# A change to a kernel

A Trainium2 kernel in Tile for eight cores. Each change is traced through the code before it is run; then its result is given, and at the end why.

## The inputs

From the reference program:

~~~python
kernel_name = 'mk_hybrid_d1_jaxref_r8_1a0be8'
~~~

The reference program's inputs, by name, type and shape, before any split over the cores:

~~~text
L0_attn_a_x: bfloat16 [8, 512, 128]
L0_attn_a_w_qkv: bfloat16 [384, 128]
L0_attn_a_w_gated: bfloat16 [128, 128]
L0_attn_a_w_proj: bfloat16 [128, 128]
L0_attn_a_gn_weight: bfloat16 [128]
L0_attn_a_gn_bias: bfloat16 [128]
L0_attn_b_log_dt: bfloat16 [128, 1]
L0_attn_b_log_A_real: bfloat16 [128, 16]
L0_attn_b_A_imag: bfloat16 [128, 16]
L0_attn_b_B: bfloat16 [128, 16, 2]
L0_attn_b_C: bfloat16 [128, 16, 2]
L0_attn_b_D: bfloat16 [128]
L0_ffn_router_w: bfloat16 [128, 4]
L0_ffn_router_b: bfloat16 [4]
L0_ffn_w1: bfloat16 [4, 128, 512]
L0_ffn_w3: bfloat16 [4, 128, 512]
L0_ffn_w2: bfloat16 [4, 512, 128]
~~~

## The kernel

This version passes the check below.

~~~python
import numpy as np
import ml_dtypes
import concourse.bass as bass
import concourse.tile as tile
from concourse import mybir
DT = mybir.dt
F32 = DT.float32
BF = DT.bfloat16
HF = DT.float16
ACT = mybir.ActivationFunctionType
ALU = mybir.AluOpType
AX = mybir.AxisListType
GROUPS = [list(range(8))]
def input_shard_spec():
    return {"L0_attn_a_x": (("core_a", "core_b", "hbm"), None, None)}
def _tables():
    T, NH, D = 512, 16, 8
    t = np.arange(T, dtype=np.float64)
    half = np.arange(0, D, 2, dtype=np.float64)
    inv = 1.0 / 10000.0 ** (half / D)
    fr = np.repeat(t[:, None] * inv[None], 2, axis=-1)
    sv = (half + 0.4 * D) / (1.4 * D)
    sc = np.repeat(sv[None] ** ((t - T // 2) / 512.0)[:, None], 2, axis=-1)
    cos, sin = np.cos(fr), np.sin(fr)
    gam = 1.0 - 2.0 ** (-5.0 - np.arange(NH))
    dec = gam[:, None] ** (t - 256.0)[None]
    out = np.zeros((128, 4, T))
    for h in range(NH):
        s = slice(8 * h, 8 * h + 8)
        out[s, 0] = (cos / sc).T / dec[h][None]
        out[s, 1] = (sin / sc).T / dec[h][None]
        out[s, 2] = (cos * sc).T * dec[h][None] * D ** -0.5
        out[s, 3] = (sin * sc).T * dec[h][None] * D ** -0.5
    return out.astype(np.float16)
def _consts_bf():
    c = np.zeros((128, 448))
    c[:, 0:128] = np.eye(128)
    for o in range(0, 128, 2):
        c[o + 1, 128 + o] = -1.0
        c[o, 128 + o + 1] = 1.0
    p = np.arange(128)
    c[:, 256:288] = np.arange(32)[None] >= (p % 32)[:, None]
    c[:, 288:320] = (np.arange(32)[None] // 8) == ((p % 32) // 8)[:, None]
    for m in range(128):
        c[m // 16 * 16 + m % 8 * 2 + m // 8 % 2, 320 + m] = 1.0
    return c.astype(ml_dtypes.bfloat16)
def _rep():
    c = np.zeros((128, 4, 4, 32), dtype=np.float16)
    for r in range(4):
        for s in range(32):
            c[32 * r + s, r, :, s] = 1.0
    return c.reshape(128, 4, 128)
def _consts_f32():
    c = np.zeros((128, 152), dtype=np.float32)
    p = np.arange(128)
    for j in range(4):
        c[:, j] = (p // 8) % 4 == j
    c[:, 4:8] = -0.5
    c[:, 8:136] = ((p[:, None] // 8) == (p[None] // 8)) / 8.0
    c[:, 136:152] = np.e
    return c
class _Op:
    __slots__ = ("alts", "deps", "acq", "due", "at", "n", "grp", "send")
class _Plan:
    def __init__(self, banks):
        self.ops = []
        self.banks = {k: list(v) for k, v in banks.items()}
        self.grps = {}
    def op(self, eng, dur, fn, deps=(), acq=None, rel=None, due=None, at=0.0, grp=None, send=False):
        o = _Op()
        o.alts = eng if isinstance(eng, list) else [(eng, dur, fn, rel)]
        o.deps = [d if isinstance(d, tuple) else (d, 0.0) for d in deps if d is not None]
        o.acq, o.due, o.at, o.n, o.send = acq, due, at, len(self.ops), send
        o.grp = None
        if len(o.alts) > 1:
            o.grp = self.grps.setdefault(grp if grp is not None else ("op", o.n), len(self.grps))
        self.ops.append(o)
        return o
    def run(self, order, choice):
        held = {}
        assert sorted(order) == list(range(len(self.ops)))
        for n in order:
            o = self.ops[n]
            eng, _, fn, rel = o.alts[choice[o.grp] if o.grp is not None else 0]
            if o.acq:
                held[o.acq] = self.banks[o.acq[0]].pop(0)
            if fn is not None:
                fn(*([held[o.acq]] if o.acq else []))
            if rel:
                self.banks[rel[0]].append(held.pop(rel))
ORDER = [
    111, 66, 0, 156, 21, 83, 67, 1, 35, 68, 157, 69, 22, 158, 23, 112, 159, 24, 70, 113, 160, 71, 25, 72, 114,
    2, 161, 73, 115, 96, 74, 84, 75, 97, 3, 26, 116, 77, 4, 27, 76, 78, 43, 5, 52, 79, 44, 6, 45, 53, 80, 28,
    46, 85, 29, 36, 47, 117, 37, 57, 7, 30, 38, 32, 58, 31, 8, 81, 39, 40, 90, 9, 33, 50, 118, 10, 34, 162,
    41, 51, 11, 59, 42, 16, 163, 60, 91, 147, 54, 119, 48, 20, 148, 120, 174, 49, 164, 12, 121, 175, 165, 55,
    13, 166, 61, 129, 82, 180, 167, 18, 168, 169, 56, 92, 181, 14, 123, 98, 93, 170, 94, 62, 99, 130, 171,
    192, 63, 86, 193, 122, 100, 102, 87, 64, 124, 172, 19, 103, 186, 88, 104, 17, 65, 173, 105, 141, 125, 106,
    89, 187, 126, 176, 95, 177, 101, 201, 202, 15, 188, 203, 107, 178, 189, 182, 204, 108, 127, 183, 205, 184,
    194, 128, 135, 109, 190, 206, 179, 195, 137, 110, 185, 138, 136, 196, 207, 131, 208, 191, 139, 132, 197,
    209, 142, 256, 257, 133, 198, 143, 258, 210, 149, 144, 259, 211, 212, 199, 150, 134, 260, 213, 145, 140,
    214, 200, 261, 146, 151, 262, 215, 263, 152, 216, 264, 217, 366, 153, 367, 225, 154, 265, 232, 368, 226,
    248, 369, 266, 155, 227, 249, 370, 233, 267, 218, 246, 268, 219, 228, 371, 269, 239, 220, 372, 221, 222,
    270, 234, 311, 223, 312, 373, 235, 224, 313, 374, 229, 314, 240, 236, 271, 241, 272, 375, 242, 283, 376,
    315, 273, 237, 377, 284, 274, 378, 230, 316, 379, 275, 247, 317, 276, 295, 231, 277, 318, 380, 278, 289,
    243, 238, 381, 319, 279, 250, 382, 290, 383, 280, 320, 244, 296, 384, 321, 411, 245, 251, 412, 385, 301,
    322, 386, 387, 252, 281, 388, 323, 399, 253, 282, 324, 389, 254, 302, 390, 285, 325, 303, 286, 400, 287,
    326, 304, 393, 327, 391, 305, 394, 297, 392, 328, 288, 329, 291, 255, 330, 298, 356, 292, 331, 332, 293,
    350, 333, 401, 299, 351, 334, 402, 403, 294, 357, 413, 338, 414, 335, 415, 300, 339, 306, 395, 307, 336,
    396, 308, 344, 337, 407, 309, 397, 405, 408, 340, 398, 341, 406, 342, 352, 345, 404, 353, 409, 354, 346,
    343, 347, 310, 348, 358, 359, 410, 360, 416, 349, 417, 355, 361, 418, 362, 419, 363, 364, 420, 365,
]
CHOICE = [
    1, 1, 1, 1, 1, 2, 1, 1, 0, 0, 0, 0, 0, 0, 0, 0, 0, 0, 0, 0, 0, 0, 0, 2, 0, 1, 1, 0, 1, 1, 1, 0, 1, 1, 1,
    0, 0, 0, 2, 1, 2, 0, 0, 1, 0, 1, 0, 0, 2, 0, 0, 0, 0, 1, 0, 0, 0, 0, 0, 0, 0, 1, 1, 0, 2, 0,
]
def kernel(tc, ins, outs):
    with tc.manual_schedule():
        _body(tc, ins, outs)
def _body(tc, ins, outs):
    nc = tc.nc
    V, S, P, PE, SP = nc.vector, nc.scalar, nc.gpsimd, nc.tensor, nc.sync
    out = outs[0]
    x = ins["L0_attn_a_x"]
    tabs_d = nc.inline_tensor(_tables(), name="rope_tabs")
    cbf_d = nc.inline_tensor(_consts_bf(), name="consts_bf")
    ch_d = nc.inline_tensor(np.eye(128, dtype=np.float16), name="ident_h")
    rep_d = nc.inline_tensor(_rep(), name="rep_h")
    cf_d = nc.inline_tensor(_consts_f32(), name="consts_f32")
    with tc.tile_pool(name="sb", bufs=1) as sb, tc.tile_pool(
        name="wk", bufs=8
    ) as wk, tc.tile_pool(name="ps", bufs=1, space=bass.MemoryType.PSUM) as ps:
        bank = lambda b, shape, dt, nm: ps.tile(shape, dt, name=nm, offset=2048 * b)
        x_sb = sb.tile([128, 4, 128], BF, name="x_sb")
        wq_sb = sb.tile([128, 3, 128], BF, name="wq_sb")
        wgp = sb.tile([128, 2, 128], BF, name="wgp")
        tabs = sb.tile([128, 4, 512], HF, name="tabs")
        cb = sb.tile([128, 448], BF, name="cb")
        ih = sb.tile([128, 128], HF, name="ih")
        cf = sb.tile([128, 152], F32, name="cf")
        rep = sb.tile([128, 4, 128], HF, name="rep")
        xr = sb.tile([128, 4, 128], BF, name="xr")
        w1 = sb.tile([128, 4, 512], BF, name="w1")
        w3 = sb.tile([128, 4, 512], BF, name="w3")
        w2 = sb.tile([128, 4, 4, 128], BF, name="w2")
        rw = sb.tile([128, 4], BF, name="rw")
        rb = sb.tile([128, 4], BF, name="rb")
        gnwb = sb.tile([128, 2], BF, name="gnwb")
        ldt = sb.tile([128, 1], BF, name="ldt")
        lar = sb.tile([128, 16], BF, name="lar")
        aim = sb.tile([128, 16], BF, name="aim")
        Bm = sb.tile([128, 16, 2], BF, name="Bm")
        Cm = sb.tile([128, 16, 2], BF, name="Cm")
        Dm = sb.tile([128, 1], BF, name="Dm")
        SP.dma_start(x_sb[:], x[0].rearrange("(p i) c -> p i c", i=4))
        S.dma_start(cb[:], cbf_d[:, :])
        SP.dma_start(wq_sb[:], ins["L0_attn_a_w_qkv"].rearrange("(k o) c -> o k c", k=3))
        S.dma_start(ih[:], ch_d[:, :])
        P.dma_start(ldt[:], ins["L0_attn_b_log_dt"][:, :])
        P.dma_start(lar[:], ins["L0_attn_b_log_A_real"][:, :])
        P.dma_start(aim[:], ins["L0_attn_b_A_imag"][:, :])
        SP.dma_start(wgp[:, 0], ins["L0_attn_a_w_gated"][:, :])
        SP.dma_start(wgp[:, 1], ins["L0_attn_a_w_proj"][:, :])
        SP.dma_start(tabs[:], tabs_d[:, :, :])
        SP.dma_start(cf[:], cf_d[:, :])
        SP.dma_start(rep[:], rep_d[:, :, :])
        SP.dma_start(xr[:], x[0].rearrange("(i p) c -> p i c", i=4))
        SP.dma_start(Bm[:], ins["L0_attn_b_B"][:, :, :])
        SP.dma_start(Cm[:], ins["L0_attn_b_C"][:, :, :])
        SP.dma_start(gnwb[:, 0:1], ins["L0_attn_a_gn_weight"].rearrange("(c o) -> c o", o=1))
        SP.dma_start(gnwb[:, 1:2], ins["L0_attn_a_gn_bias"].rearrange("(c o) -> c o", o=1))
        SP.dma_start(Dm[:], ins["L0_attn_b_D"].rearrange("(c o) -> c o", o=1))
        SP.dma_start(rw[:], ins["L0_ffn_router_w"][:, :])
        SP.dma_start(rb[:], ins["L0_ffn_router_b"].rearrange("(o e) -> o e", o=1).to_broadcast([128, 4]))
        SP.dma_start(w1[:], ins["L0_ffn_w1"].rearrange("e d f -> d e f"))
        SP.dma_start(w3[:], ins["L0_ffn_w3"].rearrange("e d f -> d e f"))
        SP.dma_start(w2[:], ins["L0_ffn_w2"].rearrange("e (p b) d -> p e b d", b=4))
        ident = cb[:, 0:128]
        mask32 = cb[:, 256:288]
        tmask = cb[:, 288:320]
        Vt = sb.tile([128, 4, 128], HF, name="Vt")
        Vb = sb.tile([128, 4, 16, 32], HF, name="Vb")
        Vp = sb.tile([128, 4, 4, 128], HF, name="Vp")
        Qg = sb.tile([128, 4, 512], BF, name="Qg")
        upad = sb.tile([128, 4, 240], HF, name="upad")
        wz = sb.tile([128, 512], BF, name="wz")
        lgs = [sb.tile([128, 8], F32, name="lg%d" % i) for i in range(8)]
        V.memzero(wz[:])
        V.memzero(Vb[:])
        dmy = sb.tile([128, 4], F32, name="dmy")
        S.activation(dmy[:], wz[:, 0:4], ACT.Silu)
        nhalf = sb.tile([128, 4], F32, name="nhalf")
        P.memset(nhalf[:], -0.5)
        euler = sb.tile([128, 16], F32, name="euler")
        P.memset(euler[:], float(np.e))
        S.copy(Qg[:], wz[:].unsqueeze(1).to_broadcast([128, 4, 512]))
        def warm(b, n):
            w_ = bank(b, [128, 512], F32, "warm")
            for _ in range(n):
                PE.matmul(w_[:], wz[:, 0:128], wz[:], start=True, stop=True, skip_group_check=True)
        def ssm_prep():
            f = lambda n, nm: sb.tile([128, n] if isinstance(n, int) else [128] + list(n), F32, name=nm)
            ldf, dtv, laf, are = f(1, "ldf"), f(1, "dtv"), f(16, "laf"), f(16, "are")
            P.tensor_copy(ldf[:], ldt[:])
            P.tensor_tensor(dtv[:], euler[:, 0:1], ldf[:], ALU.pow)
            yield
            P.tensor_copy(laf[:], lar[:])
            P.tensor_tensor(are[:], euler[:], laf[:], ALU.pow)
            yield
            X, X2, W = f((2, 16), "X"), f((2, 16), "X2"), f((4, 16), "W")
            S2, den, rden, hdt = f(16, "S2"), f(16, "den"), f(16, "rden"), f(1, "hdt")
            P.tensor_scalar(X[:, 0], are[:], dtv[:], -0.5, ALU.mult, ALU.mult)
            P.tensor_scalar(X[:, 1], aim[:], dtv[:], 0.5, ALU.mult, ALU.mult)
            P.tensor_mul(X2[:], X[:], X[:])
            yield
            P.tensor_scalar(den[:], X[:, 0], -2.0, 1.0, ALU.mult, ALU.add)
            P.tensor_add(S2[:], X2[:, 0], X2[:, 1])
            P.tensor_add(den[:], den[:], S2[:])
            KT["recip"] = (rden[:], den[:])
            P.tensor_scalar(hdt[:], dtv[:], 0.5, None, ALU.mult)
            P.tensor_scalar(W[:, 0], X[:, 0], -1.0, 1.0, ALU.mult, ALU.add)
            P.tensor_scalar(W[:, 0], W[:, 0], hdt[:], None, ALU.mult)
            P.tensor_scalar(W[:, 1], X[:, 1], hdt[:], None, ALU.mult)
            P.tensor_scalar(W[:, 2], S2[:], -1.0, 1.0, ALU.mult, ALU.add)
            P.tensor_scalar(W[:, 3], X[:, 1], 2.0, None, ALU.mult)
            t1, t2 = f((4, 2, 16), "t1"), f((4, 2, 16), "t2")
            BC = f((1, 2, 16), "BC")
            Y = f((15, 2, 16), "Y")
            slot = lambda a, n, st=1: Y[:, a : a + (n - 1) * st + 1 : st]
            def cmul(o, a, b, n):
                b0 = b[:, 0:1].unsqueeze(1).to_broadcast([128, n, 2, 16])
                b1 = b[:, 1:2].unsqueeze(1).to_broadcast([128, n, 2, 16])
                yield P.tensor_mul(t1[:, 0:n], a, b0)
                yield P.tensor_mul(t2[:, 0:n], a, b1)
                yield P.tensor_sub(o[:, :, 0], t1[:, 0:n, 0], t2[:, 0:n, 1])
                yield P.tensor_add(o[:, :, 1], t1[:, 0:n, 1], t2[:, 0:n, 0])
            for _ in cmul(BC[:], Bm[:].rearrange("p n c -> p c n").unsqueeze(1), Cm[:].rearrange("p n c -> p c n"), 1):
                pass
            yield
            P.tensor_mul(
                Y[:, 0:2].rearrange("p s c n -> p (s c) n"), W[:], rden[:].unsqueeze(1).to_broadcast([128, 4, 16])
            )
            yield
            yield from cmul(slot(3, 1), BC[:], Y[:, 0], 1)
            yield from cmul(slot(2, 2, 2), slot(1, 2, 2), Y[:, 1], 2)
            yield from cmul(slot(5, 3), slot(2, 3), Y[:, 2], 3)
            Zq = Y[:, 3:15].rearrange("p (g s) c n -> p g s c n", s=3)
            u1, u2 = f((2, 2, 16), "u1"), f((2, 2, 16), "u2")
            bb = lambda c: Y[:, 5, c : c + 1].unsqueeze(1).to_broadcast([128, 2, 2, 16])
            yield P.tensor_mul(u1[:], Zq[:, 0:2, 0:2, 0], bb(0))
            yield P.tensor_mul(u2[:], Zq[:, 0:2, 0:2, 1], bb(1))
            P.tensor_sub(Zq[:, 2:4, 0:2, 0], u1[:], u2[:])
            Kt = KT["t"] = f(8, "Kt")
            KT["sum"] = lambda: V.tensor_reduce(
                Kt[:].rearrange("p (g s) -> p g s", s=2), Zq[:, :, 0:2, 0], AX.X, ALU.add
            )
            KT["d"] = lambda: P.tensor_add(Kt[:, 0:1], Kt[:, 0:1], Dm[:])
            yield
        dK = sb.tile([128, 8, 128], HF, name="dK")
        KT = {}
        prep = ssm_prep()
        def pump(n):
            for _ in range(n):
                next(prep, None)
        def ln_a(src, n, nm):
            st = wk.tile([128, n, 6], F32, name="st_" + nm)
            mv = wk.tile([128, n, 2], F32, name="mv_" + nm)
            rs = wk.tile([128, n], F32, name="rs_" + nm)
            for i in range(n):
                V.bn_stats(st[:, i], src(i))
            for i in range(n):
                V.bn_aggr(mv[:, i], st[:, i])
            V.tensor_scalar(rs[:], mv[:, :, 1], 1e-5, None, ALU.add)
            P.tensor_tensor(rs[:], rs[:], nhalf[:, 0:n], ALU.pow)
            return mv, rs
        def norm(eng, o, src, mv, rs, i=0):
            eng.tensor_scalar(o, src, mv[:, i, 0:1], rs[:, i : i + 1], ALU.subtract, ALU.mult)
        T = {}
        f32s = lambda n, nm: [sb.tile([128, 128], F32, name="%s%d" % (nm, i)) for i in range(n)]
        x2s, x2r, x3 = f32s(4, "x2s"), f32s(4, "x2r"), f32s(4, "x3")
        x4s = [sb.tile([128, 128], BF, name="x4s%d" % i) for i in range(4)]
        x4r = [sb.tile([64, 8, 2, 128], BF, name="x4r%d" % i) for i in range(4)]
        warm(7, 8)
        l0 = ln_a(lambda i: x_sb[:, i], 2, "l1a")
        l1 = ln_a(lambda i: x_sb[:, 2 + i], 2, "l1b")
        wTa = bank(0, [128, 512], F32, "wTa")
        PE.matmul(wTa[:, 0:256], wq_sb[:, 0], cb[:, 0:256], start=True, stop=True)
        PE.matmul(wTa[:, 256:512], wq_sb[:, 1], cb[:, 0:256], start=True, stop=True)
        wTb = bank(1, [128, 512], F32, "wTb")
        PE.matmul(wTb[:, 0:128], wq_sb[:, 2], ident, start=True, stop=True)
        PE.matmul(wTb[:, 128:256], wgp[:, 0], ident, start=True, stop=True)
        PE.matmul(wTb[:, 256:384], wgp[:, 1], ident, start=True, stop=True)
        wT = sb.tile([128, 7, 128], BF, name="wT")
        S.copy(wT[:, 0:4], wTa[:].rearrange("p (k c) -> p k c", k=4))
        S.copy(wT[:, 4:7], wTb[:, 0:384].rearrange("p (k c) -> p k c", k=3))
        xn = sb.tile([128, 4, 128], HF, name="xn")
        xnT = sb.tile([128, 512], HF, name="xnT")
        xnTv = xnT[:].rearrange("c (p i) -> c i p", i=4)
        for h, (mv, rs) in enumerate((l0, l1)):
            xT_ps = bank(4 + h, [128, 2, 128], HF, "xT_ps")
            for i in range(2):
                norm(V, xn[:, 2 * h + i], x_sb[:, 2 * h + i], mv, rs, i)
                PE.transpose(xT_ps[:, i], xn[:, 2 * h + i], ih[:])
            S.copy(xnTv[:, 2 * h : 2 * h + 2], xT_ps[:])
        cc_ctx = tc.collective(
            replica_groups=GROUPS, shared_outs=[t[:] for t in x2r] + [t[:] for t in x4r], sems=8
        )
        cc = cc_ctx.__enter__()
        V.memzero(Vp[:])
        V.memzero(upad[:, :, 0:112])
        pump(2)
        for t_ in lgs:
            P.memset(t_[:, 4:8], -3.0e38)
        gnw32 = sb.tile([128, 1], F32, name="gnw32")
        pump(1)
        warm(6, 2)
        pq = {}
        for n, b in enumerate([2, 0, 3]):
            pq[b] = bank(n, [128, 512], F32, "pq%d" % b)
            PE.matmul(pq[b][:], wT[:, b], xnT[:], start=True, stop=True)
        pv = bank(4, [128, 4, 128], F32, "pv")
        for a in range(4):
            PE.matmul(pv[:, a], xnT[:, 128 * a : 128 * a + 128], wT[:, 4], start=True, stop=True)
        pq[1] = bank(3, [128, 512], F32, "pq1")
        PE.matmul(pq[1][:], wT[:, 1], xnT[:], start=True, stop=True)
        pg = bank(5, [128, 512], F32, "pg")
        PE.matmul(pg[:], wT[:, 5], xnT[:], start=True, stop=True)
        kq = sb.tile([128, 512], HF, name="kq")
        kr = sb.tile([128, 512], HF, name="kr")
        qr0 = sb.tile([128, 512], HF, name="qr0")
        gT = sb.tile([128, 512], HF, name="gT")
        qq, qr, ka, kb = (sb.tile([128, 512], BF, name=n) for n in ("qq", "qr", "ka", "kb"))
        kT = sb.tile([128, 512], BF, name="kT")
        qT = sb.tile([128, 512], BF, name="qT")
        S.copy(kq[:], pq[2][:])
        V.tensor_mul(qq[:], pq[0][:], tabs[:, 2])
        S.copy(kr[:], pq[3][:])
        V.tensor_mul(ka[:], kq[:], tabs[:, 0])
        S.copy(Vt[:], pv[:])
        V.tensor_mul(kb[:], kr[:], tabs[:, 1])
        S.copy(qr0[:], pq[1][:])
        V.tensor_add(kT[:], ka[:], kb[:])
        V.tensor_mul(qr[:], qr0[:], tabs[:, 3])
        V.tensor_add(qT[:], qq[:], qr[:])
        ktp = bank(7, [128, 4, 128], BF, "ktp")
        for a in range(4):
            PE.transpose(ktp[:, a], kT[:, 128 * a : 128 * a + 128], ident)
        vr = bank(0, [128, 4, 512], F32, "vr")
        for r in range(4):
            PE.matmul(
                vr[:, r],
                rep[:, r],
                Vt[:].rearrange("p a c -> p (a c)"),
                start=True,
                stop=True,
            )
        ktok = sb.tile([128, 4, 128], BF, name="ktok")
        Kx = sb.tile([128, 16, 4, 32], BF, name="Kx")
        kTc = kT[:].rearrange("p (c t) -> p c t", t=32)
        def vb(copy, j):
            J = slice(32 * j, 32 * j + 32)
            copy(
                Vb[J, :, :, 8 * j : 8 * j + 8],
                vr[J].rearrange("s r (q j d) -> s r q j d", j=4, d=8)[:, :, :, j],
            )
        order = lambda t: t.rearrange("c (u b a) -> c u a b", b=2, a=8)
        toks = lambda t: t.rearrange("c (u a b) -> c u a b", b=2, a=8)
        S.activation(order(gT[:]), toks(pg[:]), ACT.Silu)
        S.copy(ktok[:], ktp[:])
        vb(S.copy, 0)
        vb(S.copy, 1)
        for j in range(4):
            V.tensor_scalar(Kx[:, :, j, :], kTc, cf[:, j : j + 1], None, ALU.mult)
        vb(S.copy, 2)
        vb(S.copy, 3)
        for r in range(1, 4):
            V.tensor_copy(Vp[0 : 32 * r, :, r], Vt[0 : 32 * r])
        for g in range(4):
            P.tensor_copy(Qg[32 * g : 32 * g + 32, g], qT[32 * g : 32 * g + 32, :])
        Pm = sb.tile([128, 4, 16, 32], HF, name="Pm")
        sc = [bank(4 + g, [128, 16, 32], F32, "sc%d" % g) for g in range(4)]
        for c in range(16):
            for g in range(4):
                G = slice(32 * g, 32 * g + 32)
                PE.matmul(
                    sc[g][:, c],
                    Kx[G, c].rearrange("p j s -> p (j s)"),
                    qT[G, 32 * c : 32 * c + 32],
                    start=True,
                    stop=True,
                    skip_group_check=True,
                )
        Sp = bank(0, [128, 4, 4, 32], F32, "Sp")
        for a in range(4):
            for g in range(4):
                G = slice(32 * g, 32 * g + 32)
                PE.matmul(
                    Sp[G, a], ktok[:, a, G], Vp[:, a, :, G], start=(a == 0), stop=False, skip_group_check=True
                )
        for a in range(3):
            for g in range(4):
                G = slice(32 * g, 32 * g + 32)
                PE.matmul(
                    Sp[G, a + 1 : 4].rearrange("p a r v -> p (a r) v"),
                    ktok[:, a, G],
                    Vt[:, a, G].unsqueeze(1).to_broadcast([128, 4 * (3 - a), 32]),
                    start=False,
                    stop=(a == 2),
                    skip_group_check=True,
                )
        sc3 = sb.tile([128, 16, 32], HF, name="sc3")
        mk = mask32.unsqueeze(1).to_broadcast([128, 16, 32])
        V.tensor_mul(Pm[:, 0], sc[0][:], mk)
        S.copy(sc3[:], sc[3][:])
        V.tensor_mul(Pm[:, 1], sc[1][:], mk)
        V.tensor_mul(Pm[:, 2], sc[2][:], mk)
        Tr = sb.tile([128, 16, 32], BF, name="Tr")
        Ts = sb.tile([128, 16, 32], BF, name="Ts")
        S.copy(Tr[:], Sp[:].rearrange("p a r v -> p (a r) v"))
        V.tensor_mul(Pm[:, 3], sc3[:], mk)
        V.tensor_mul(Ts[:], Tr[:], tmask.unsqueeze(1).to_broadcast([128, 16, 32]))
        P.tensor_copy(gnw32[:], gnwb[:, 0:1])
        pump(1)
        V.reciprocal(*KT["recip"])
        pump(5)
        yh = [bank(1 + h, [128, 256], F32, "y%d" % h) for h in range(2)]
        for g0 in (0, 2):
            for c in range(16):
                a, r = c // 4, c % 4
                for g in (g0, g0 + 1):
                    PE.matmul(
                        yh[c // 8][32 * g : 32 * g + 32, 32 * (c % 8) : 32 * (c % 8) + 32],
                        Vb[:, r, 4 * a + g],
                        Pm[:, g, c],
                        start=(c % 8 == 0),
                        stop=False,
                        skip_group_check=True,
                    )
        for c in range(1, 16):
            for g in range(4):
                PE.matmul(
                    yh[c // 8][32 * g : 32 * g + 32, 32 * (c % 8) : 32 * (c % 8) + 32],
                    Ts[:, c],
                    Qg[:, g, 32 * c : 32 * c + 32],
                    start=False,
                    stop=False,
                    skip_group_check=True,
                )
        warm(3, 3)
        st = sb.tile([128, 2, 6], F32, name="gst")
        me = sb.tile([128, 2], F32, name="me")
        for h in range(2):
            V.bn_stats(st[:, h], yh[h][:])
        V.bn_aggr(me[:], st[:].rearrange("p r s -> p (r s)"))
        V.scalar_tensor_tensor(me[:, 1:2], me[:, 0:1], me[:, 0:1], me[:, 1:2], ALU.mult, ALU.add)
        gst = bank(0, [128, 2], F32, "gst_ps")
        PE.matmul(gst[:], cf[:, 8:136], me[:], start=True, stop=True)
        gy = sb.tile([128, 512], HF, name="gy")
        V.tensor_mul(order(gy[:, 0:256]), toks(yh[0][:]), order(gT[:, 0:256]))
        gm = sb.tile([128, 2], F32, name="gm")
        V.tensor_copy(gm[:], gst[:])
        nv = sb.tile([128, 1], F32, name="nv")
        V.scalar_tensor_tensor(nv[:], gm[:, 0:1], gm[:, 0:1], gm[:, 1:2], ALU.mult, ALU.subtract)
        V.tensor_scalar(nv[:], nv[:], -1.0, 1e-5, ALU.mult, ALU.add)
        ga = sb.tile([128, 1], F32, name="ga")
        P.tensor_tensor(ga[:], nv[:], nhalf[:, 0:1], ALU.pow)
        V.tensor_mul(order(gy[:, 256:512]), toks(yh[1][:]), order(gT[:, 256:512]))
        mw = sb.tile([128, 1], F32, name="mw")
        warm(3, 3)
        V.tensor_scalar(mw[:], gm[:, 0:1], gnw32[:], -1.0, ALU.mult, ALU.mult)
        nb = sb.tile([128, 1], F32, name="nb")
        wpa = sb.tile([128, 128], BF, name="wpa")
        wpb = sb.tile([128, 128], BF, name="wpb")
        V.tensor_scalar(wpa[:], wT[:, 6], ga[:], gnw32[:], ALU.mult, ALU.mult)
        V.scalar_tensor_tensor(nb[:], mw[:], ga[:], gnwb[:, 1:2], ALU.mult, ALU.add)
        V.tensor_scalar(wpb[:], wT[:, 6], nb[:], None, ALU.mult)
        x1 = sb.tile([128, 4, 128], F32, name="x1")
        pps = [bank(4 + i, [128, 128], F32, "pp") for i in range(4)]
        for i in range(4):
            PE.matmul(pps[i][:], cb[:, 320:448], xr[:, i], start=True, stop=False)
        gyv = gy[:].rearrange("c (i p) -> c i p", i=4)
        gTv = gT[:].rearrange("c (i p) -> c i p", i=4)
        for i in range(4):
            PE.matmul(pps[i][:], gyv[:, i], wpa[:], start=False, stop=False)
        for i in range(4):
            PE.matmul(pps[i][:], gTv[:, i], wpb[:], start=False, stop=True)
        warm(3, 5)
        pl = _Plan({"tp": [0], "h1": [2, 3], "h3": [4, 5], "op": [1, 6], "ss": [7]})
        op = pl.op
        SLOT = 0.9
        POST = [j in (0, 4) for j in range(8)]
        cnt = [0]
        def mk_(nm, shape, dt):
            cnt[0] += 1
            return sb.tile(shape, dt, name="%s_%d" % (nm, cnt[0]))
        def ln_ops(key, src, deps, o_dt, eng):
            st_ = mk_("st", [128, 6], F32)
            mv_ = mk_("mv", [128, 2], F32)
            rs_ = mk_("rs", [128, 1], F32)
            T[key] = mk_("xn", [128, 128], o_dt)
            a = T["stat", key] = op("DVE", 0.2, lambda: V.bn_stats(st_[:], src), deps)
            a = op("DVE", 0.075, lambda: V.bn_aggr(mv_[:], st_[:]), [a])
            a = op("DVE", 0.07, lambda: V.tensor_scalar(rs_[:], mv_[:, 1:2], 1e-5, None, ALU.add), [a])
            a = op("Pool", 0.51, lambda: P.tensor_tensor(rs_[:], rs_[:], nhalf[:, 0:1], ALU.pow), [a])
            f = lambda E_: lambda: E_.tensor_scalar(
                T[key][:], src, mv_[:, 0:1], rs_[:], ALU.subtract, ALU.mult
            )
            if eng == "psum":
                return op("DVE", 0.32, f(V), [a])
            return op([("DVE", 0.26, f(V), None), ("Pool", 0.76, f(P), None)], 0, None, [a])
        def a_chain(j, xin, dep, eng):
            def transp(b):
                T["tp", j] = bank(b, [128, 128], HF, "mtp")
                PE.transpose(T["tp", j][:], T["xn", j][:], ih[:])
            xT = T["xT", j] = mk_("mxT", [128, 128], HF)
            m8 = mk_("m8", [128, 8], F32)
            ns = mk_("mns", [128, 1], F32)
            th = mk_("mth", [128, 4], F32)
            dg = None if POST[j] else mk_("mdg", [128, 4, 128], HF)
            xg = None if POST[j] else mk_("mxg", [128, 4, 128], HF)
            T["xg", j] = xg
            sel = mk_("msel", [128, 4], F32)
            gt = T["gt", j] = mk_("mgt", [128, 4], F32)
            lg = lgs[j]
            def logits(b):
                lp = T["lp", j] = bank(b, [128, 4], F32, "mlp")
                PE.matmul(lp[:], xT[:], rw[:], start=True, stop=True)
            n = ln_ops(("xn", j), xin, dep, HF, eng)
            t = op("PE", 0.07, transp, [n], acq=("tp", j))
            c = op("ACT", 0.16, lambda: S.copy(xT[:], T["tp", j][:]), [t], rel=("tp", j))
            l = op("PE", 0.06, logits, [c], acq=("tp", ("l", j)))
            m = op("DVE", 0.07, lambda: V.tensor_add(lg[:, 0:4], T["lp", j][:], rb[:]), [l], rel=("tp", ("l", j)))
            m = op("DVE", 0.08, lambda: V.max(m8[:], lg[:]), [m])
            fs = lambda E_: lambda: E_.tensor_scalar(ns[:], m8[:, 0:1], m8[:, 1:2], -0.5, ALU.add, ALU.mult)
            fe = lambda E_: lambda: E_.tensor_scalar(sel[:], lg[:, 0:4], m8[:, 1:2], 0.5, ALU.is_ge, ALU.mult)
            s_ = op([("DVE", 0.13, fs(V), None), ("Pool", 0.23, fs(P), None)], 0, None, [m])
            e = op([("DVE", 0.13, fe(V), None), ("Pool", 0.27, fe(P), None)], 0, None, [m])
            h = op("ACT", 0.19, lambda: S.activation(th[:], lg[:, 0:4], ACT.Tanh, bias=ns[:]), [s_])
            g = op("DVE", 0.07, lambda: V.scalar_tensor_tensor(gt[:], th[:], 1.0, sel[:], ALU.add, ALU.mult), [h, e])
            if POST[j]:
                return c, g, c
            d = op(
                "Pool",
                1.0,
                lambda: P.tensor_mul(
                    dg[:],
                    ih[:].unsqueeze(1).to_broadcast([128, 4, 128]),
                    gt[:].unsqueeze(2).to_broadcast([128, 4, 128]),
                ),
                [g],
            )
            def xgm(b):
                T["gp", j] = bank(b, [128, 4, 128], F32, "mgp")
                PE.matmul(T["gp", j][:], T["xn", j][:], dg[:], start=True, stop=True)
            q = op("PE", 0.265, xgm, [n, d], acq=("op", ("x", j)))
            x_ = op("ACT", 0.48, lambda: S.copy(xg[:], T["gp", j][:]), [q], rel=("op", ("x", j)))
            return c, g, x_
        def experts(j, xT_op, g_op, xg_op, x_op, xin, xout):
            prev = x_op
            post = POST[j]
            acc = mk_("acc", [128, 128], F32) if post else None
            for e in range(4):
                k = 4 * j + e
                base = k * SLOT
                def f_h(nm, w, src, k=k, e=e):
                    def f(b):
                        T[nm, k] = bank(b, [128, 4, 128], F32, "m" + nm)
                        for q in range(4):
                            PE.matmul(
                                T[nm, k][:, q],
                                w[:, e].rearrange("d (p b) -> d b p", b=4)[:, q],
                                src(),
                                start=True,
                                stop=True,
                            )
                    return f
                xt = lambda: T["xT", j][:]
                xs = xt if post else lambda e=e: T["xg", j][:, e]
                def f_si(k=k):
                    T["s1", k] = wk.tile([128, 4, 128], HF, name="ms1")
                    S.activation(T["s1", k][:], T["h1", k][:], ACT.Silu)
                def f_cp(k=k):
                    T["c3", k] = wk.tile([128, 4, 128], HF, name="mc3")
                    S.copy(T["c3", k][:], T["h3", k][:])
                def f_mu(E_, src, k=k):
                    T["hh", k] = wk.tile([128, 4, 128], BF, name="mhh")
                    E_.tensor_mul(T["hh", k][:], T[src, k][:], T["s1", k][:])
                okey = ("op", k) if post else ("op", ("t", j))
                def f_o(b=None, e=e, okey=okey, k=k):
                    if b is not None:
                        T[okey] = bank(b, [128, 128], F32, "mop")
                    for f in range(4):
                        PE.matmul(
                            T[okey][:],
                            T["hh", k][:, f],
                            w2[:, e, f],
                            start=(f == 0 and (post or e == 0)),
                            stop=(f == 3 and (post or e == 3)),
                        )
                def f_acc(e=e, k=k):
                    V.scalar_tensor_tensor(
                        xout if e == 3 else acc[:],
                        T["op", k][:],
                        T["gt", j][:, e : e + 1],
                        xin if e == 0 else acc[:],
                        ALU.mult,
                        ALU.add,
                    )
                o1 = op("PE", 0.265, f_h("h1", w1, xt), [xT_op], acq=("h1", k), due=base - 0.9)
                si = op("ACT", 0.48, f_si, [o1], rel=("h1", k))
                o3 = op("PE", 0.265, f_h("h3", w3, xs), [xg_op], acq=("h3", k), due=base - 0.3)
                h3 = ("h3", k)
                cp = op([("", 0, None, None), ("ACT", 0.48, f_cp, h3), ("ACT", 0.48, f_cp, h3)], 0, None, [o3], grp=h3)
                mu = op(
                    [
                        ("DVE", 0.6, lambda f=f_mu: f(V, "h3"), h3),
                        ("DVE", 0.34, lambda f=f_mu: f(V, "c3"), None),
                        ("Pool", 1.11, lambda f=f_mu: f(P, "c3"), None),
                    ],
                    0,
                    None,
                    [si, cp],
                    grp=h3,
                )
                if post:
                    oo = op("PE", 0.265, f_o, [mu], acq=okey, due=base + 1.5 * SLOT)
                    prev = op("DVE", 0.26, f_acc, [oo, prev, g_op], rel=okey, due=base + 1.9 * SLOT)
                else:
                    oo = op(
                        "PE", 0.265, f_o, [mu] + ([oo] if e else []), acq=None if e else okey, due=base + 1.5 * SLOT
                    )
            if not post:
                prev = op(
                    "DVE",
                    0.2,
                    lambda: V.tensor_add(xout, T["op", ("t", j)][:], xin),
                    [oo, x_op],
                    rel=("op", ("t", j)),
                    due=base + 1.9 * SLOT,
                )
            return prev
        def send2(j):
            T["inc", j] = cc.remote_dma_broadcast_einops(
                x2r[j][:], x2s[j][:], remote_sem=cc.sems[j], rearrange="R (S a) d -> S (R a) d"
            )
        def send4(i):
            inc = cc.remote_dma_broadcast_einops(
                x4r[i][:], x4s[i][:], remote_sem=cc.sems[4 + i], repeat="R (l b a) d -> S (R a) l b d", sizes={"l": 8, "a": 8}
            )
            cc.wait_inc(cc.sems[4 + i], inc, acquire=[x4r[i][:]])
            SP.dma_start(
                out.rearrange("l (i p b) d -> i p l (b d)", i=4, b=2)[i], x4r[i][:].rearrange("p l b d -> p l (b d)")
            )
        def ssm(i, sent):
            def recv():
                cc.wait_inc(cc.sems[i], T["inc", i], acquire=[x2r[i][:]])
            def transp(b):
                T["stp", i] = bank(b, [128, 128], HF, "stp")
                PE.transpose(T["stp", i][:], T["un", i][:], ih[:])
            def conv(b):
                yp = T["syp", i] = bank(b, [128, 128], F32, "syp")
                for s in range(8):
                    o = 112 - 16 * s
                    PE.matmul(yp[:], upad[:, i, o : o + 128], dK[:, s], start=(s == 0), stop=(s == 7))
            r = op("DVE", 0.0, recv, [(sent, 1.0)])
            n = ln_ops(("un", i), x2r[i][:], [r], HF, "any")
            t = op("PE", 0.07, transp, [n], acq=("ss", ("t", i)))
            c = op("ACT", 0.16, lambda: S.copy(upad[:, i, 112:240], T["stp", i][:]), [t], rel=("ss", ("t", i)))
            y_ = op("PE", 0.52, conv, [c] + dKo, acq=("ss", ("y", i)))
            return op("DVE", 0.2, lambda: V.tensor_add(x3[i][:], T["syp", i][:], x2r[i][:]), [y_], rel=("ss", ("y", i)))
        pr = None
        for d_ in (0.28, 0.28, 0.21, 0.21, 0.34, 0.34, 0.24, 0.24, 0.28, 0.28, 0.28):
            pr = op("Pool", d_, lambda: next(prep, None), [pr])
        ks = op("DVE", 0.2, lambda: KT["sum"](), [pr])
        kd = op("Pool", 0.2, lambda: KT["d"](), [ks])
        dKo = []
        for s in range(8):
            fd = lambda E_, s=s: lambda: E_.tensor_scalar(dK[:, s], ih[:], KT["t"][:, s : s + 1], None, ALU.mult)
            fa = lambda s=s: S.activation(dK[:, s], ih[:], ACT.Copy, scale=KT["t"][:, s : s + 1])
            alts = [("ACT", 0.29, fa, None), ("Pool", 0.57, fd(P), None), ("DVE", 0.17, fd(V), None)]
            dKo.append(op(alts, 0, None, [kd if s == 0 else ks]))
        sents = []
        for j in range(4):
            copy = lambda j=j: S.copy(x1[:, j], pps[j][:])
            if j < 2:
                xT_op, g_op, xg_op = a_chain(j, pps[j][:], [], "psum")
                xo = op("ACT", 0.16, copy, [T["stat", ("xn", j)]])
            else:
                xo = op("ACT", 0.16, copy)
                xT_op, g_op, xg_op = a_chain(j, x1[:, j], [xo], "any")
            fin = experts(j, xT_op, g_op, xg_op, xo, x1[:, j], x2s[j][:])
            sd = op("Pool", 0.1, lambda j=j: send2(j), [fin], send=True)
            sents.append(op("DMA", 0.18, None, [(sd, 0.5)]))
        for i in range(4):
            j = 4 + i
            x3o = ssm(i, sents[i])
            xT_op, g_op, xg_op = a_chain(j, x3[i][:], [x3o], "any")
            fin = experts(j, xT_op, g_op, xg_op, x3o, x3[i][:], x4s[i][:])
            sd = op("Pool", 0.1, lambda i=i: send4(i), [fin], due=(4 * j + 5) * SLOT, send=True)
            bc = op("DMA", 0.73, None, [(sd, 0.3)])
            op("DMA", 0.8, None, [(bc, 1.3)])
        pl.run(ORDER, CHOICE)
        cc_ctx.__exit__(None, None, None)
~~~

## The check

Each version is built for the chip and then run in the instruction-level simulator with its race detector on. The run must end, and the outputs must be finite and agree with the reference within bounds. A version can fail by a data race, a semaphore race, a deadlock, NaN or inf, wrong values, a read of memory that it has not written, or a refusal by the build. The simulator fills memory that was never written with NaN and refuses most reads of bytes that still belong to an earlier tile. Tile gives a tile its slot at its first write; tiles of one tag take their slots in the order in which the code first writes them, while other ready work may be reordered; a deadlock over slots is found when the kernel is built. The race detector takes semaphore waits and drains, with what follows from them, as order. Queue order serves between TensorE's matmuls and transposes, except in the row-tile case below; on another engine it does not order a compute instruction's write after an earlier compute instruction's read, whatever the distance. It also counts as data races, when nothing orders them, two engines on one PSUM bank and 32-partition quadrant, reads included; two matmuls from different row tiles of one tiling mode into one bank and quadrant; and two Pool instructions in which different Q7 cores both read or both write the same 16 partitions, the cores being counted from each operand's start partition. A wait on an engine's compute instruction covers its earlier compute instructions. Most reads of SBUF or PSUM bytes last written under another tensor's name are refused, padding included.

## Change 1, to the kernel above

~~~diff
--- before.py
+++ after.py
@@ -320,10 +320,8 @@
         pv = bank(4, [128, 4, 128], F32, "pv")
         for a in range(4):
             PE.matmul(pv[:, a], xnT[:, 128 * a : 128 * a + 128], wT[:, 4], start=True, stop=True)
-        pq[1] = bank(3, [128, 512], F32, "pq1")
+        pq[1] = bank(5, [128, 512], F32, "pq1")
         PE.matmul(pq[1][:], wT[:, 1], xnT[:], start=True, stop=True)
-        pg = bank(5, [128, 512], F32, "pg")
-        PE.matmul(pg[:], wT[:, 5], xnT[:], start=True, stop=True)
         kq = sb.tile([128, 512], HF, name="kq")
         kr = sb.tile([128, 512], HF, name="kr")
         qr0 = sb.tile([128, 512], HF, name="qr0")
@@ -341,9 +339,6 @@
         V.tensor_add(kT[:], ka[:], kb[:])
         V.tensor_mul(qr[:], qr0[:], tabs[:, 3])
         V.tensor_add(qT[:], qq[:], qr[:])
-        ktp = bank(7, [128, 4, 128], BF, "ktp")
-        for a in range(4):
-            PE.transpose(ktp[:, a], kT[:, 128 * a : 128 * a + 128], ident)
         vr = bank(0, [128, 4, 512], F32, "vr")
         for r in range(4):
             PE.matmul(
@@ -353,6 +348,9 @@
                 start=True,
                 stop=True,
             )
+        ktp = bank(7, [128, 4, 128], BF, "ktp")
+        for a in range(4):
+            PE.transpose(ktp[:, a], kT[:, 128 * a : 128 * a + 128], ident)
         ktok = sb.tile([128, 4, 128], BF, name="ktok")
         Kx = sb.tile([128, 16, 4, 32], BF, name="Kx")
         kTc = kT[:].rearrange("p (c t) -> p c t", t=32)
@@ -364,16 +362,16 @@
             )
         order = lambda t: t.rearrange("c (u b a) -> c u a b", b=2, a=8)
         toks = lambda t: t.rearrange("c (u a b) -> c u a b", b=2, a=8)
-        S.activation(order(gT[:]), toks(pg[:]), ACT.Silu)
+        for j in range(2):
+            S.activation(Kx[:, :, j, :], kTc, ACT.Copy, scale=cf[:, j : j + 1])
+        for j in range(2, 4):
+            V.tensor_scalar(Kx[:, :, j, :], kTc, cf[:, j : j + 1], None, ALU.mult)
+        for j in range(3):
+            vb(S.copy, j)
+        vb(V.tensor_copy, 3)
         S.copy(ktok[:], ktp[:])
-        vb(S.copy, 0)
-        vb(S.copy, 1)
-        for j in range(4):
-            V.tensor_scalar(Kx[:, :, j, :], kTc, cf[:, j : j + 1], None, ALU.mult)
-        vb(S.copy, 2)
-        vb(S.copy, 3)
         for r in range(1, 4):
-            V.tensor_copy(Vp[0 : 32 * r, :, r], Vt[0 : 32 * r])
+            P.tensor_copy(Vp[0 : 32 * r, :, r], Vt[0 : 32 * r])
         for g in range(4):
             P.tensor_copy(Qg[32 * g : 32 * g + 32, g], qT[32 * g : 32 * g + 32, :])
         Pm = sb.tile([128, 4, 16, 32], HF, name="Pm")
@@ -407,6 +405,8 @@
                     stop=(a == 2),
                     skip_group_check=True,
                 )
+        pg = bank(3, [128, 512], F32, "pg")
+        PE.matmul(pg[:], wT[:, 5], xnT[:], start=True, stop=True)
         sc3 = sb.tile([128, 16, 32], HF, name="sc3")
         mk = mask32.unsqueeze(1).to_broadcast([128, 16, 32])
         V.tensor_mul(Pm[:, 0], sc[0][:], mk)
@@ -416,9 +416,14 @@
         Tr = sb.tile([128, 16, 32], BF, name="Tr")
         Ts = sb.tile([128, 16, 32], BF, name="Ts")
         S.copy(Tr[:], Sp[:].rearrange("p a r v -> p (a r) v"))
+        S.activation(order(gT[:]), toks(pg[:]), ACT.Silu)
         V.tensor_mul(Pm[:, 3], sc3[:], mk)
         V.tensor_mul(Ts[:], Tr[:], tmask.unsqueeze(1).to_broadcast([128, 16, 32]))
         P.tensor_copy(gnw32[:], gnwb[:, 0:1])
+        wpb = sb.tile([128, 128], BF, name="wpb")
+        gnb32 = sb.tile([128, 1], F32, name="gnb32")
+        P.tensor_copy(gnb32[:], gnwb[:, 1:2])
+        P.tensor_scalar(wpb[:], wT[:, 6], gnb32[:], None, ALU.mult)
         pump(1)
         V.reciprocal(*KT["recip"])
         pump(5)
@@ -455,7 +460,6 @@
         gst = bank(0, [128, 2], F32, "gst_ps")
         PE.matmul(gst[:], cf[:, 8:136], me[:], start=True, stop=True)
         gy = sb.tile([128, 512], HF, name="gy")
-        V.tensor_mul(order(gy[:, 0:256]), toks(yh[0][:]), order(gT[:, 0:256]))
         gm = sb.tile([128, 2], F32, name="gm")
         V.tensor_copy(gm[:], gst[:])
         nv = sb.tile([128, 1], F32, name="nv")
@@ -463,26 +467,24 @@
         V.tensor_scalar(nv[:], nv[:], -1.0, 1e-5, ALU.mult, ALU.add)
         ga = sb.tile([128, 1], F32, name="ga")
         P.tensor_tensor(ga[:], nv[:], nhalf[:, 0:1], ALU.pow)
-        V.tensor_mul(order(gy[:, 256:512]), toks(yh[1][:]), order(gT[:, 256:512]))
-        mw = sb.tile([128, 1], F32, name="mw")
+        for h in range(2):
+            H = slice(256 * h, 256 * h + 256)
+            V.scalar_tensor_tensor(
+                order(gy[:, H]), toks(yh[h][:]), gm[:, 0:1], order(gT[:, H]), ALU.subtract, ALU.mult
+            )
         warm(3, 3)
-        V.tensor_scalar(mw[:], gm[:, 0:1], gnw32[:], -1.0, ALU.mult, ALU.mult)
-        nb = sb.tile([128, 1], F32, name="nb")
         wpa = sb.tile([128, 128], BF, name="wpa")
-        wpb = sb.tile([128, 128], BF, name="wpb")
         V.tensor_scalar(wpa[:], wT[:, 6], ga[:], gnw32[:], ALU.mult, ALU.mult)
-        V.scalar_tensor_tensor(nb[:], mw[:], ga[:], gnwb[:, 1:2], ALU.mult, ALU.add)
-        V.tensor_scalar(wpb[:], wT[:, 6], nb[:], None, ALU.mult)
         x1 = sb.tile([128, 4, 128], F32, name="x1")
+        gTv = gT[:].rearrange("c (i p) -> c i p", i=4)
         pps = [bank(4 + i, [128, 128], F32, "pp") for i in range(4)]
         for i in range(4):
             PE.matmul(pps[i][:], cb[:, 320:448], xr[:, i], start=True, stop=False)
+        for i in range(4):
+            PE.matmul(pps[i][:], gTv[:, i], wpb[:], start=False, stop=False)
         gyv = gy[:].rearrange("c (i p) -> c i p", i=4)
-        gTv = gT[:].rearrange("c (i p) -> c i p", i=4)
         for i in range(4):
-            PE.matmul(pps[i][:], gyv[:, i], wpa[:], start=False, stop=False)
-        for i in range(4):
-            PE.matmul(pps[i][:], gTv[:, i], wpb[:], start=False, stop=True)
+            PE.matmul(pps[i][:], gyv[:, i], wpa[:], start=False, stop=True)
         warm(3, 5)
         pl = _Plan({"tp": [0], "h1": [2, 3], "h3": [4, 5], "op": [1, 6], "ss": [7]})
         op = pl.op
~~~

### Trace

1. The hunks, in diff order.
 - `pq[1]` moves from bank 3 to bank 5, and the early `pg` in bank 5 is removed.
 - The `ktp` transposes (bank 7) move behind the `vr` matmuls (banks 0-3).
 - The silu leaves this place. `Kx` j=0,1 goes to ScalarE and j=2,3 stays on VectorE. `vb` 0-2 is on ScalarE and `vb` 3 on VectorE. `ktok` is copied after them. The three `Vp` copies go to Pool.
 - `pg` is allocated in bank 3 after the `Sp` matmuls, and the silu follows the `Tr` copy.
 - `wpb` is made on Pool from a new `gnb32`.
 - The two `gy` multiplies become `scalar_tensor_tensor` with `gm[:, 0:1]`; `mw` and `nb` go.
 - The `pps` groups run xr, then `gTv`/`wpb`, then `gyv`/`wpa`, and `stop=True` moves to the last.

2. `pq[1] = bank(5, ...)`: who last held bank 5? It was `xT_ps` for h=1, read by `S.copy(xnTv[:, 2:4], xT_ps[:])`. The matmul reads `xnT`, which that copy writes, so it waits for the copy in any case. The output is 512 fp32, exactly 2048 bytes. `qr0` reads it under its own name. `sc[1]` takes bank 5 next and follows the `S.copy(qr0[:], pq[1][:])` that releases it. Closed.

3. `vr` in banks 0-3 replaces `pq2`, `pq0` and `pq3` in banks 0, 1, 2; bank 3 has no earlier holder. The matmuls need `Vt`, and the readers of the old tiles are `kq`, `qq` and `kr`. None of these waits for `vr`. `ktp` in bank 7 follows `warm(7, 8)` on the same TensorE. It needs `kT`, made by VectorE from `kq`, `kr` and the tables.

4. Can the new order of the queues lock?
 - ScalarE: kq, kr, Vt, qr0, Kx0, Kx1, vb0, vb1, vb2, ktok, sc3, Tr, silu.
 - TensorE: projections, vr, ktp, sc, Sp, pg, y.
 - VectorE: qq, ka, kb, kT, qr, qT, Kx2, Kx3, vb3, then Pm.
 - Kx0 waits for `kT`, which needs kq and kr, both earlier on ScalarE. vb0 waits for vr, which waits for Vt, also earlier. ktok waits for ktp, which follows vr.
 - sc[3] in bank 7 waits for ktok. Sp waits for all `vb` readers, for ktok and for Pool's Vp copies, none of which waits on Sp.
 - pg waits for the same readers of vr's bank 3. The silu waits for pg. No cycle appears.

5. Two engines on `vr`: `vb(V.tensor_copy, 3)` reads partitions 96-127 while ScalarE reads 0-31, 32-63 and 64-95. The Trainium skill's PSUM page measures a collision per bank and 32-partition quadrant, and different quadrants run clean. Here J is exactly one quadrant for each j. The outputs `Vb[J, :, :, 8j:8j+8]` lie in disjoint partitions, zeroed by VectorE earlier. Closed by `J = slice(32 * j, 32 * j + 32)`.

6. `Kx` on ScalarE: `S.activation(Kx[:, :, j, :], kTc, ACT.Copy, scale=cf[:, j : j + 1])`. The output and input are both [128, 16, 32]. The scale is an fp32 [128, 1] in SBUF holding 1 or 0, and scale may be a per-partition pointer operand. j=0,1 and j=2,3 cover all four slots once. The sc matmuls read both halves, so Tile gives TensorE a wait on each engine. Values are unchanged: the mask is 0 or 1 and the result bf16.

7. `P.tensor_copy(Vp[0 : 32 * r, :, r], Vt[0 : 32 * r])`: r=1 covers 32 partitions, r=2 covers 64, r=3 covers 96, always from partition 0. Both operands are SBUF fp16, legal on Pool. Do Q7 cores clash? Core k serves partitions 16k to 16k+15 in all three, for reads of `Vt` and for writes. The Qg copies with start 32g take each partition range once, so among themselves no 16 partitions are met by two cores. The remainder of `Vp` comes from `V.memzero(Vp[:])`, ordered by Tile across engines. Closed for the Vp copies among themselves and for the Qg copies among themselves.

8. `pg = bank(3, ...)`: after vr, bank 3 has no user until `warm(3, 3)`. `Sp` reuses only bank 0, and the y tiles banks 1 and 2. The silu reads all of pg into `order(gT[:])`, and the warm matmul must wait for that read. Who reads `gT` before the silu? The first readers are the `gy` instructions and the `gTv` matmuls, both later in the code. Closed.

9. `gnb32` is written by `P.tensor_copy(gnb32[:], gnwb[:, 1:2])`, then `P.tensor_scalar(wpb[:], wT[:, 6], gnb32[:], None, ALU.mult)`. The DMA into gnwb column 1 precedes it in the code. `wT[:, 6]` is the third part of `S.copy(wT[:, 4:7], ...)`, the projection. All operands are SBUF, and the pointer scalar is fp32. Tile orders the Pool read behind the Pool write.

10. Arithmetic. Before: Wp·ga·w·(y·g) + Wp·(b − mean·w·ga)·g. After: Wp·ga·w·((y − mean)·g) + Wp·b·g. These are equal. `ALU.subtract, ALU.mult` with in0 = y, scalar = mean, in1 = g gives (y − mean)·g. `gm[:, 0:1]` is the group mean, since `cf[:, 8:136]` averages over eight channels of `me`. Subtracting before the fp16 rounding does not lose accuracy.

11. Legality of the new `scalar_tensor_tensor`. H = 0:256, then 256:512; u=16, a=8, b=2. `order(gy[:, H])` has steps 16, 1, 8: three free dims that do not merge. `toks(yh[h][:])` merges into one run. Only one tensor input is from PSUM, so the limit of one holds. The scalar is an SBUF [128, 1] fp32, and the output is fp16 in SBUF. Starts are all partition 0, so no quadrant mismatch. Does the instruction have room for three free dims beside a scalar? The skill's VectorE scalar page names a layout of three 3-D patterns without an immediate, which keeps this question open. The Trainium skill does not say which layout this instruction takes, so no refusal follows, and no guarantee either.

12. `gy` timing: both halves now need `gm`, which VectorE wrote from `gst` in bank 0; `ga` runs on Pool meanwhile. `nv` reads gm columns 0 and 1, and nothing rewrites gm. The yh tiles in banks 1 and 2 keep their accumulation until these reads. The later users of banks 1 and 2 are the `op` and `h1` tiles, behind the reads. With `mw` and `nb` gone, no remaining line names them.

13. The `pps` groups: each of banks 4-7 gets one `start=True` matmul, then wpb, then wpa with `stop=True`. Within a bank there is one group, and the flag clears once. Banks 4-7 held the sc tiles, read by Pm and sc3 before. `gTv` is now defined before its use, and `gyv` too. `wpa` still takes `ga` and `gnw32`. Closed.

14. Weighing. Banks, queue order, quadrants and arithmetic all close on printed lines. The riskiest new access is the `scalar_tensor_tensor` over three free dims with a pointer scalar, where a build refusal would be the first failure. Its memories, types and values close with `order(gy[:, H]), toks(yh[h][:]), gm[:, 0:1], order(gT[:, H])`, and only its encoding stays open. The forecast is that the version passes, with that reservation.

Verdict before the run: it passes the check (chance of passing: 66 in 100).

### Result

The version was refused by the build.

~~~text
AssertionError: scalar_tensor_tensor: in1 lowers to [[512, 128], [16, 16], [1, 8], [8, 2]], which has 3 free dimensions of more than one element; the compiler back end takes at most two besides the partition dimension (contiguous dimensions merge: slice or rearrange the operand so that they do, or issue one scalar_tensor_tensor per outer index) (the compiler back end: "ScalarTensorTensor instruction requires 2D or 3D inputs")
~~~

## Trying a fix

Step 11 named this risk and left it open. The refused `in1` is `order(gT[:, H])`: its steps 16, 1, 8 over 16, 8, 2 cannot merge, and `order(gy[:, H])` has the same shape. Fixing `b` leaves both with two free dimensions, so the repair issues one instruction per `b`.

~~~diff
--- before.py
+++ after.py
@@ -470,7 +470,13 @@
         for h in range(2):
             H = slice(256 * h, 256 * h + 256)
-            V.scalar_tensor_tensor(
-                order(gy[:, H]), toks(yh[h][:]), gm[:, 0:1], order(gT[:, H]), ALU.subtract, ALU.mult
-            )
+            for b in range(2):
+                V.scalar_tensor_tensor(
+                    order(gy[:, H])[:, :, :, b],
+                    toks(yh[h][:])[:, :, :, b],
+                    gm[:, 0:1],
+                    order(gT[:, H])[:, :, :, b],
+                    ALU.subtract,
+                    ALU.mult,
+                )
         warm(3, 3)
         wpa = sb.tile([128, 128], BF, name="wpa")
~~~

With b fixed, `gT` and `gy` are read and written as 16 groups of 8 adjacent elements, and `yh` with step 2, so no operand has more than two free dimensions. The four instructions cover the 512 columns once, all on VectorE, with the same pairing and arithmetic. The index runs on the fourth dimension, as `vb` does. What remains is a fault in the moved banks or queues that the refusal hid; the recount of those finds none. Chance of passing: 84 in 100.

The patched version passed the check.

The build accepts the patched version, and its race and value checks pass; it was not run on a chip. The patch cures the fault: every element of both halves is still computed once, with the same subtraction and product. It gives up one instruction per half for two. Bounding `in1` and the output together leaves open whether the output alone would have been refused. The moved banks and queues passed only together.

## Why change 1 failed

The deciding rule is the compiler back end's, and it comes from the message: `scalar_tensor_tensor` takes at most two unmerged free dimensions besides the partition dimension. Before the change the same `order` views stood in `V.tensor_mul(order(gy[:, 0:256]), toks(yh[0][:]), order(gT[:, 0:256]))`. What protected them was the instruction, since the build accepted `tensor_mul` with that pattern.

On a chip. The build refuses this version, so no program exists and nothing reaches a chip.

The trace in hindsight. Step 11 worked out the right steps and asked the right question, but left it open. The layout that it compared against, three 3-D patterns without an immediate, was not tied to `scalar_tensor_tensor`, so it could not settle the matter. The step counted the dimensions of gy and not explicitly those of `order(gT[:, H])`, although the view is the same.

Step 14 then turned an open legality question into a forecast of a pass. The diff itself showed the warning: it exchanges `V.tensor_mul` for `V.scalar_tensor_tensor` and keeps the same four-axis views, so acceptance under the first did not carry over. The patched version keeps the other lines of the change and passed, in line with what steps 4, 5, 10 and 13 closed on queues, quadrants, arithmetic and groups.

To carry over. When a change folds a scalar into an elementwise operation by replacing `tensor_mul` with `scalar_tensor_tensor`, count each tensor input's unmerged free dimensions again. At most two besides the partition dimension are accepted, even where `tensor_mul` took three. The message speaks of inputs, and no run shows the limit for the output.
